# A change to a kernel

A Trainium2 kernel in raw Bass. Each change is traced through the code before it is run; then its result is given, and at the end why.

## The inputs

From the reference program:

~~~python
kernel_name = 'mk_prb_d1_jaxref_r8_21e11b'
~~~

The reference program's inputs, by name, type and shape:

~~~text
L0_attn_x: float32 [8, 512, 128]
L0_attn_Wq: float32 [128, 128]
L0_attn_Wk: float32 [128, 128]
L0_attn_Wv: float32 [128, 128]
L0_attn_Wb: float32 [16, 128]
L0_attn_bb: float32 [16]
L0_attn_Wo: float32 [128, 128]
L0_attn_bo: float32 [128]
L0_attn_scale: float32 [128]
L0_ffn_g1: float32 [128]
L0_ffn_g2: float32 [128]
L0_ffn_wq: float32 [128, 1024]
L0_ffn_wk: float32 [128, 256]
L0_ffn_wv: float32 [128, 256]
L0_ffn_wo: float32 [1024, 128]
L0_ffn_router_w: float32 [128, 8]
L0_ffn_router_b: float32 [8]
L0_ffn_w1: float32 [8, 128, 256]
L0_ffn_w2: float32 [8, 128, 256]
L0_ffn_w3: float32 [8, 256, 128]
~~~

## The kernel

This version passes the check below. Parts that the changes do not touch are left out, as marked.

~~~python
import concourse.bass as bass
from concourse import mybir
from contextlib import ExitStack
F32 = mybir.dt.float32
F32R = mybir.dt.float32r
I32 = mybir.dt.int32
BF16 = mybir.dt.bfloat16
U32 = mybir.dt.uint32
ALU = mybir.AluOpType
ACT = mybir.ActivationFunctionType
AX = mybir.AxisListType
B, T, D = 8, 512, 128
P = 128
NT = T // P
LH, LD = 16, 8
HQ, HKV, HD = 16, 4, 64
G = HQ // HKV
E, HID = 8, 256
CAP = (B * T) // 8
# ... lines 20 to 29 stand in the diff
for _n, _w in CONST:
    COFF[_n] = (_at, _w)
    _at += _w
NCONST = _at
# ... lines 34 to 40 left out
def body_steps():
    side = {n: [] for n in range(HQ)}
    def put(n, at, *steps):
        side[n] += [(at, st) for st in steps]
# ... lines 45 to 47 left out
        later, rel = (n + 1, rel) if n + 1 < HQ else (0, rel - 1)
# ... lines 49 to 76 left out
    put(6, 5, ("P2", -1, 0))
    put(7, 3, ("P3", -1, 0))
# ... lines 79 to 86 stand in the diff
    put(8, 3, ("LM", 1, 0))
    put(9, 1, ("LMR", 1, 0))
# ... lines 89 to 117 left out
    steps = []
# ... lines 119 to 127 left out
        for at, group in enumerate(main):
# ... lines 129 to 146 left out
        self.steps, self.at, self.total = {}, {}, {}
# ... lines 148 to 169 left out
        own = self.at[body].get((name, kind, rel, i))
        if own is not None:
            return self.base(b, body, name) + own
        before = {0: (-1,), 1: (0, 1), B - 1: (1,), B: (B - 1,), -1: ()}[body]
# ... lines 174 to 186 left out
        before = {0: -1, 1: 1, B - 1: 1, B: B - 1}.get(body)
# ... lines 188 to 193 left out
def attention_kernel(nc, x, w_lin, w_lout, w_att, w_out, w_up, w_down, w_router, g1, rows, consts, out):
    ctx = ExitStack()
    with ctx:
        def sb(name, shape, dt=F32):
            return ctx.enter_context(nc.sbuf_tensor(name, shape, dt))
        def sem(name):
            return ctx.enter_context(nc.semaphore(name))
        c_all = sb("c_all", [P, NCONST])
# ... lines 202 to 206 left out
        def const(name):
            a, w = COFF[name]
            return c_all[:, a:a + w]
        def row(name):
            a, w = ROFF[name]
            return rows_sb[:, a:a + w]
# ... lines 213 to 219 left out
        xt = sb("xt", [P, 2, NT, D])
        xn = sb("xn", [P, NT, D])
        xres = sb("xres", [P, NT, D])
        xg = sb("xg", [P, NT, D])
        sq = sb("sq", [P, NT, D])
        st = sb("st", [P, 10, NT])
        xgt = sq[:, :, :].rearrange("p n d -> p (n d)")
# ... lines 227 to 232 left out
        rot = sb("rot", [P, 2, T])
        r_a = sb("r_a", [P, 2, T])
        r_m = sb("r_m", [P, 2, T])
        r_sin = sb("r_sin", [P, 2, T])
        r_swap = sb("r_swap", [P, 2, T])
        row_h = sb("row_h", [P, 2, T], F32R)
        row_l = sb("row_l", [P, 2, T], F32R)
        qk_l = sb("qk_l", [P, 2, T])
# ... lines 241 to 243 left out
        beta_w = sb("beta_w", [P, T])
        vT, z_w, rden_w = r_m[:, 1, :], r_a[:, 0, :], r_a[:, 1, :]
        rden_l = sb("rden_l", [P, NT, LH])
# ... lines 247 to 253 stand in the diff
        qs = sb("qs", [P, NQ, T], F32R)
        v1 = sb("v1", [P, NT * HKV, HD])
        half = sb("half", [P, NT])
        NPT = P * (NT * (NT + 1) // 2)
        NH = 4
# ... lines 259 to 261 left out
        p_area = sb("p_area", [P, NH * NPT])
        prob = p_area[:, :].rearrange("p (a n) -> p a n", a=NH)
        pt = sb("pt", [P, NH, NPT])
# ... lines 265 to 271 stand in the diff
        mi = sb("mi", [P, NT])
        eq = sb("eq", [P, NT, E])
# ... lines 274 to 278 left out
        emi = sb("emi", [P, NT, 2, E])
        tk = sb("tk", [P, 10, NT, 2])
# ... lines 281 to 317 stand in the diff
        s_ed = sem("s_ed")
        s_ea = sem("s_ea")
# ... lines 320 to 345 left out
        s_wr = sem("s_wr")
        s_tr = sem("s_tr")
# ... lines 348 to 355 stand in the diff
        s_top = sem("s_top")
        s_share = sem("s_share")
        s_pick = sem("s_pick")
        s_rk = sem("s_rk")
# ... lines 360 to 375 stand in the diff
        s_ehc = sem("s_ehc")
        s_ehp = sem("s_ehp")
        s_ehg = sem("s_ehg")
        s_eht = sem("s_eht")
# ... lines 380 to 396 stand in the diff
        POFF = [sum(T - P * i for i in range(j)) for j in range(NT)]
        QOFF = [sum(P * (i + 1) for i in range(qt)) for qt in range(NT)]
# ... lines 399 to 402 left out
        def bcast(ap, n):
            return ap.unsqueeze(2).to_broadcast([ap.shape[0], ap.shape[1], n])
        def tile(ap, n):
            return ap[:, n * P:(n + 1) * P]
# ... lines 407 to 419 left out
        def in_rows(b, rel, kind, i, earlier=0):
# ... lines 421 to 432 left out
        def _(sp):
# ... lines 434 to 442 left out
            sp.dma_start(xt[:, 1], xv[1]).then_inc(s_x[1], 16)
            def body(b, which):
                def at(name, kind, rel, i):
                    return order.value(b, which, name, kind, rel, i)
                for kind, rel, i in order.steps[which]:
# ... lines 448 to 452 left out
                    elif kind in ("Q", "K"):
# ... lines 454 to 456 left out
                        for to in range(0, P, HD // 2):
                            of = to ^ (HD // 2)
                            sp.dma_start(r_swap[to:to + HD // 2, r, :], r_sin[of:of + HD // 2, r, :]).then_inc(done, 16)
# ... lines 460 to 468 left out
                    elif kind == "KL":
                        sp.wait_ge(s_low, at("low", kind, rel, i))
                        r = turn_of("K", i)
                        done, _ = in_rows(b, rel, "K", i)
                        for a in range(2):
                            for to in (0, HD):
# ... lines 475 to 537 stand in the diff
                own = pool_own[0]
                for kind, rel, i in order.steps[which]:
                    if kind in ("QR", "KR"):
                        when(pool, *own)
                        own = (s_rot, at("rot", kind, rel, i))
                        pool.wait_ge(s_ed, at("ed", kind[0], rel, i))
# ... lines 544 to 549 stand in the diff
                        r, k = before(pair, 1, HQ // 2)
                        when(pool, s_fill, at("fill", "RR", rel + r, k))
                        nc.gpsimd.tensor_copy(rden_q[:, :, a, :],
                                              rden[:, i % NH, :].unsqueeze(2).to_broadcast([P, NT, HD])).then_inc(s_wr, 1)
                    if kind in ("LR", "ZB"):
# ... lines 555 to 562 left out
                        if kind == "LR":
                            dst = wide[:, :, :].rearrange("p n (h d) -> p n h d", h=LH)
                            part = zb[:, 0].unsqueeze(3).to_broadcast([P, NT, LH, LD])
                        else:
                            dst = wide[:, :, :].rearrange("p n (d h) -> p n d h", h=LH)
                            part = rden_l[:, :, :].unsqueeze(2).to_broadcast([P, NT, LD, LH])
                        nc.gpsimd.tensor_copy(dst, part).then_inc(s_wide, 1)
                    if kind == "LK":
                        pool.wait_ge(s_vrep, 16 * (b + 1))
                        pool.wait_ge(s_lphi, at("lphi", "LE", rel, 1))
                        nc.gpsimd.tensor_tensor(seen[:, i, :], seen[:, i, :], kl, ALU.mult).then_inc(s_kv, 1)
                    if kind in ("LO", "ZO"):
                        pool.wait_ge(s_scan, at("scan", {"LO": "LS", "ZO": "ZS"}[kind], rel, i))
                        mine = seen[:, i, :] if kind == "LO" else z_w
                        nc.gpsimd.tensor_tensor(mine, mine, ql, ALU.mult).then_inc(s_seen, 1)
                    if kind in ROOTS:
                        when(pool, *own)
                        own = (s_rstd, at("rstd", kind, rel, i))
                        pool.wait_ge(s_var, at("var", kind, rel, i))
                        a, o = ROOTS[kind]
# ... lines 583 to 603 stand in the diff
            def split_product(out_, lh, ll, rh, rl):
                nc.tensor.matmul(out_, lh, rh, start=True, stop=False)
                nc.tensor.matmul(out_, lh, rl, start=False, stop=False)
                return nc.tensor.matmul(out_, ll, rh, start=False, stop=True)
            def body(b, which):
                ring = order.ring(b, which)
                def at(name, kind, rel, i):
                    return order.value(b, which, name, kind, rel, i)
                for kind, rel, i in order.steps[which]:
# ... lines 613 to 627 left out
                    if kind == "M":
# ... lines 629 to 631 left out
                        if qt == 0:
                            pe.wait_ge(*in_rows(b, rel, "Q", n // 2))
                            pe.wait_ge(*in_rows(b, rel, "K", n // (2 * G)))
# ... lines 635 to 684 left out
                            last = nc.tensor.transpose(tile(bk, n), src[:, n, :], const("ident"))
# ... lines 686 to 711 left out
                            last = nc.tensor.transpose(tile(bk, n), wide[:, n, :], const("ident"))
# ... lines 713 to 732 left out
                    elif kind == "XF":
                        pe.wait_ge(s_xf, at("xf", "H1R", rel, 0))
                        for n in range(NT):
                            last = nc.tensor.transpose(tile(bk, n), xf[:, n, :], const("ident"))
# ... lines 737 to 748 left out
                            last = nc.tensor.matmul(dst, const("ones"), ohc[:, n, :, :].rearrange("p k e -> p (k e)"),
                                                    start=False, stop=True)
                        last.then_inc(s_fill, 1)
                    elif kind == "RK":
                        pe.wait_ge(s_pick, at("pick", "P3", rel, 0))
                        for n in range(NT):
                            dst = bk[:, n * E:(n + 1) * E]
                            nc.tensor.matmul(dst, const("upto"), pick[:, n, :], start=True, stop=False)
# ... lines 757 to 808 stand in the diff
            nc.scalar.activation(watt_h[:, 0:HQ * HD], watt[:, 0:HQ * HD], ACT.Copy, scale=HD ** -0.5)
            nc.scalar.activation(watt_h[:, HQ * HD:], watt[:, HQ * HD:], ACT.Copy)
            nc.scalar.activation(wlin_h[:, :], wlin[:, :], ACT.Copy).then_inc(s_wsplit, 1)
            def body(b, which):
                ring = order.ring(b, which)
                def at(name, kind, rel, i):
                    return order.value(b, which, name, kind, rel, i)
                def empty(dst, src, step):
                    act.wait_ge(s_fill, at("fill", *step))
                    nc.scalar.activation(dst, src, ACT.Copy).then_inc(s_ea, 1)
                for step in order.steps[which]:
# ... lines 820 to 860 left out
                    elif kind == "XH":
                        act.wait_ge(s_ea, at("ea", "XG", rel, 0))
                        nc.scalar.activation(xg_h[:, :], xgt[:, :], ACT.Copy).then_inc(s_hi, 1)
                    elif kind == "LW":
                        act.wait_ge(s_vst, 16 * (b + 1))
                        when(act, s_fill, at("fill", "CN", rel - 1, 0))
                        act.dma_start(lin_area[:, :], v_rows.rearrange("(h e) t -> h (e t)", e=LD)
                                      .unsqueeze(1).to_broadcast([LH, LD, LD * T])).then_inc(s_vrep, 16)
                    elif kind in ("QH", "KH"):
                        act.wait_ge(s_rot, at("rot", kind[0] + "R", rel, i))
# ... lines 871 to 874 left out
                        nc.scalar.activation(row_h[:, r, :], rot[:, r, :], ACT.Copy).then_inc(s_hi, 1)
                    elif kind == "XG":
                        act.wait_ge(s_fill, at("fill", *step))
                        nc.scalar.activation(xgt[:, :], bk[:, :], ACT.Copy, scale=g1_sb[:, :]).then_inc(s_ea, 1)
                    elif kind == "XR":
                        when(act, s_var, at("var", "H1S", -1, 0))
                        act.wait_ge(s_norm, at("norm", "LNR", rel, 0))
                        nc.scalar.activation(xres[:, :, :], xn[:, :, :], ACT.Copy).then_inc(s_res, 1)
# ... lines 883 to 885 left out
                    elif kind == "EE":
                        act.wait_ge(s_elu, at("elu", *step))
                        nc.scalar.activation(r_m[:, i, :], r_m[:, i, :], ACT.Exp).then_inc(s_eluexp, 1)
                    elif kind == "DX":
                        act.wait_ge(s_dif, at("dif", *step))
                        nc.scalar.activation(tk[:, 0, :, 1], tk[:, 0, :, 0], ACT.Exp).then_inc(s_dexp, 1)
            run_bodies(act, body)
# ... lines 893 to 919 stand in the diff
            links = [0]
            def setup(ins):
# ... lines 922 to 926 left out
            chained = [0]
            last_own = [(s_setup, 1)]
            def body(b, which):
                ring = order.ring(b, which)
                def at(name, kind, rel, i):
                    return order.value(b, which, name, kind, rel, i)
                def link(ins):
                    chained[0] += 1
                    ins.then_inc(s_chain, 1)
                    dve.wait_ge(s_chain, chained[0])
# ... lines 937 to 947 left out
                def root(of, rel, i):
                    dve.wait_ge(s_rstd, at("rstd", of, rel, i))
                    return bcast(st[:, ROOTS[of][1], :], D)
                own = last_own[0]
                for step in order.steps[which]:
                    kind, rel, i = step
                    bk = side_bank[ring[step][0]] if step in ring else None
                    if kind == "M":
                        n, qt = i
                        dve.wait_ge(s_sc, at("sc", *step))
                        v.tensor_reduce(negm[:, n % NH, qt:qt + 1], score_bank[scored(b, rel, n, qt)][:, 0:(qt + 1) * P],
                                        AX.X, ALU.max, negate=True).then_inc(s_mx, 1)
                        continue
                    if kind == "D":
                        dve.wait_ge(s_exp, at("exp", "X", rel, (i, NT - 1)))
                        v.reciprocal(rden[:, i % NH, :], den[:, i % NH, :]).then_inc(s_rden, 1)
                        continue
                    if kind == "V":
# ... lines 966 to 969 left out
                        v.tensor_tensor(oT[:, i % 2, :], bk[:, :], rden_t[:, :], ALU.mult).then_inc(s_ed, 1)
                        continue
                    if kind in ("LS", "ZS"):
# ... lines 973 to 976 left out
                        v.tensor_tensor_scan(mine, beta_w[:, :], seen[:, i, :] if kind == "LS" else kl, 0.0,
                                             ALU.mult, ALU.add).then_inc(s_scan, 1)
# ... lines 979 to 985 stand in the diff
                        dve.wait_ge(s_x[(b + rel) % 2], 16 * ((b + rel) // 2 + 1))
                        when(dve, s_res, at("res", "XR", rel - 1, 0))
# ... lines 988 to 994 left out
                    elif kind == "LNR":
                        v.tensor_tensor(xn[:, :, :], xn[:, :, :], root("LN", rel, i), ALU.mult).then_inc(s_norm, 1)
                        own = (s_norm, at("norm", *step))
                    elif kind == "LM":
                        link(v.tensor_tensor(st[:, 1, :], st[:, 3, :], st[:, 3, :], ALU.mult))
                        link(v.scalar_tensor_tensor(st[:, 1, :], st[:, 0, :], 1.0 / D, st[:, 1, :], ALU.mult, ALU.mult))
                        v.tensor_scalar(st[:, 4, :], st[:, 1, :], 1.0, EPS, ALU.mult, ALU.add).then_inc(s_var, 1)
                        own = (s_var, at("var", *step))
                    elif kind == "LMR":
                        if which == -1:
# ... lines 1005 to 1010 left out
                            v.tensor_tensor(wlin_l[:, :], wlin[:, :], wlin_h[:, :], ALU.subtract).then_inc(s_const, 1)
                        v.tensor_tensor(xg[:, :, :], xn[:, :, :], root("LM", rel, i), ALU.mult).then_inc(s_norm, 1)
# ... lines 1013 to 1061 left out
                    elif kind == "CN":
                        filled(step)
                        dve.wait_ge(s_ea, at("ea", "ZR", rel, 0))
                        v.tensor_tensor(atT[:, :], bk[:, :], rden_w, ALU.mult).then_inc(s_ed, 1)
# ... lines 1066 to 1081 left out
                    elif kind == "LYR":
                        v.tensor_tensor(yl[:, :, :], yl[:, :, :], xt[:, (b + rel) % 2], ALU.add).then_inc(s_la, 1)
                        own = (s_la, at("la", *step))
                    elif kind == "H1":
                        dve.wait_ge(s_wo, at("wo", "WO", rel, HQ // 2 - 1))
                        link(v.tensor_tensor(h1[:, :, :], xres[:, :, :],
                                             wo_bank[:, :].rearrange("p (n d) -> p n d", n=NT), ALU.add))
                        own = (s_chain, chained[0])
# ... lines 1090 to 1097 stand in the diff
                        filled(step)
                        r = turn_of(kind, i)
                        turn, name = before(PROJ.index(f"{kind}{i}"), 2, len(PROJ))
# ... lines 1101 to 1106 left out
                    elif kind in ("QL", "KL"):
                        dve.wait_ge(s_hi, at("hi", kind[0] + "H", rel, i))
                        r = turn_of(kind[0], i)
                        v.tensor_tensor(row_l[:, r, :], rot[:, r, :], row_h[:, r, :], ALU.subtract).then_inc(s_low, 1)
# ... lines 1111 to 1115 left out
                    if kind in ("LG", "G2"):
                        less = const("less").unsqueeze(1).to_broadcast([P, NT, E])
                        for k in (0,) if kind == "LG" else (1,):
# ... lines 1119 to 1123 left out
                            if k == 0:
                                v.scalar_tensor_tensor(lg[:, 1], oh[:, :, 0, :], -3.0e38, lg[:, 0], ALU.mult,
                                                       ALU.add).then_inc(s_top, 1)
# ... lines 1127 to 1129 left out
                    elif kind == "G3":
# ... lines 1131 to 1134 left out
                        v.tensor_tensor(carry[:, :, :], ohc[:, NT - 1], oh[:, NT - 1], ALU.add).then_inc(s_oh, 1)
                        v.tensor_tensor(tk[:, 0, :, 0], mx[:, 1, :], mx[:, 0, :], ALU.subtract).then_inc(s_dif, 1)
                        own = (s_dif, at("dif", "DX", rel, 0))
                    if kind == "PC":
# ... lines 1139 to 1141 left out
                        v.tensor_tensor(pos[:, :, 1, :], cnt[:, :, 1, :], pos[:, :, 0, :], ALU.add).then_inc(s_ed, 1)
                        own = (s_ed, at("ed", *step))
                    elif kind == "P2":
# ... lines 1145 to 1149 left out
                        iota = const("iota").unsqueeze(1).to_broadcast([P, NT, E])
# ... lines 1151 to 1156 left out
                    elif kind == "P3":
                        iota = const("iota").unsqueeze(1).to_broadcast([P, NT, E])
                        v.tensor_copy(pickc[:, 0], pcarry[:, :])
                        link(v.tensor_tensor(pick[:, :, :], iota, tk[:, 3, :, 0:1].to_broadcast([P, NT, E]), ALU.is_equal))
# ... lines 1161 to 1167 stand in the diff
                        fit = tk[:, 1]
                        dve.wait_ge(s_dexp, at("dexp", "DX", rel, 0))
                        link(v.tensor_scalar(tk[:, 5, :, 0], tk[:, 0, :, 1], 1.0, None, ALU.add))
# ... lines 1171 to 1174 left out
                        v.tensor_tensor(tk[:, 9, :, 0], tk[:, 7, :, 0], tk[:, 7, :, 1], ALU.add)
                        link(v.tensor_tensor(tk[:, 9, :, 1], tk[:, 8, :, 0], tk[:, 8, :, 1], ALU.add))
                        own = (s_chain, chained[0])
# ... lines 1178 to 1205 stand in the diff
            c3 = cmp[:, 0:E * B * NT].rearrange("p (e k) -> p e k", e=E)
            step(v.tensor_tensor(c3, bcast(total[:, 0], B * NT),
# ... lines 1208 to 1244 stand in the diff
    ang = np.arange(t, dtype=np.float32)[:, None] * inv.astype(np.float32)[None, :]
    ang = np.concatenate([ang, ang], axis=1)
    sign = np.concatenate([-np.ones(width // 2), np.ones(width // 2)]).astype(np.float32)
    cos, sin = np.cos(ang), np.sin(ang) * sign
    return np.tile(cos.T, (P // width, 1)), np.tile(sin.T, (P // width, 1))
def constants():
# ... lines 1251 to 1258 left out
    none = np.zeros((P, LH))
    c["pair_h"] = np.concatenate([c["pick_h"], none, none, c["pick_h"]], axis=1)
    c["iota"] = np.tile(np.arange(E), (P, 1))
# ... lines 1262 to 1267 stand in the diff
    return np.ascontiguousarray(np.concatenate([c[n] for n, _ in CONST], axis=1).astype(np.float32))
def kernel(**inputs):
    import numpy as np
# ... lines 1271 to 1295 left out
~~~

## The check

Each version is built for the chip and then run in the instruction-level simulator with its race detector on. The run must end, and the outputs must be finite and agree with the reference within bounds. A version can fail by a data race, a semaphore race, a deadlock, NaN or inf, wrong values, a read of memory that it has not written, or a refusal by the build. The simulator fills memory that was never written with NaN and refuses most reads of bytes that still belong to an earlier tile. The race detector takes semaphore waits and drains, with what follows from them, as order. Queue order serves between TensorE's matmuls and transposes, except in the row-tile case below; on another engine it does not order a compute instruction's write after an earlier compute instruction's read, whatever the distance. It also counts as data races, when nothing orders them, two engines on one PSUM bank and 32-partition quadrant, reads included; two matmuls from different row tiles of one tiling mode into one bank and quadrant; and two Pool instructions in which different Q7 cores both read or both write the same 16 partitions, the cores being counted from each operand's start partition. A wait on an engine's compute instruction covers its earlier compute instructions. Most reads of SBUF or PSUM bytes last written under another tensor's name are refused, padding included.

## Change 1, to the kernel above

~~~diff
--- before.py
+++ after.py
@@ -20,10 +20,17 @@
 SG = 4
 NS = -(-(B * NT + E - 1) // SG) * SG
 NG = NS // SG
+MOST = 2 * CAP // P
+REGION = [(E - 1) * MOST] + [e * MOST for e in range(E - 1)]
+SPARE = (E - 1) * MOST + B * NT
+NFILL, FILL = 15, 6
+W = 2 * D + 2
+RING = 4
 EPS = 1e-6
 LN_EPS = 1e-5
 CONST = [("ident", P), ("mask_qk", P), ("upto", P), ("ones", P), ("pick_h", LH),
-         ("pair_h", 64), ("iota", E), ("less", E), ("steps", B * NT), ("tiles", NS),
+         ("pair_h", 64), ("iota", E), ("less", E), ("steps", B * NT), ("tiles", NS), ("ids", B * NT),
+         ("region", E),
          ("cos_l", T), ("sin_l", T), ("cos_s", T), ("sin_s", T)]
 COFF = {}
 _at = 0
@@ -79,8 +86,8 @@
     put(7, 7, ("RA", -1, 0))
     put(8, 5, ("RK", -1, 0))
     put(9, 5, ("RB", -1, 0))
-    put(11, 5, ("RC", -1, 0))
     put(12, 3, ("R2", -1, 0))
+    put(13, 1, ("SC", -1, 0))
     put(6, 7, ("LNA", 1, 0))
     put(7, 5, ("LN", 1, 0))
     put(8, 1, ("LNR", 1, 0))
@@ -247,7 +254,7 @@
         h1 = sb("h1", [P, NT, D])
         atT = sb("atT", [P, T])
         yl = sb("yl", [P, NT, D])
-        ob = sb("ob", [P, NT, D])
+        row_out = sb("row_out", [P, NT, W])
         kh = sb("kh", [P, HKV, T], F32R)
         klo = sb("klo", [P, HKV, T], F32R)
         NQ = 8
@@ -265,7 +272,8 @@
         rden_q = sb("rden_q", [P, NT, 2, HD])
         rden_t = sb("rden_t", [P, T])
         oT = sb("oT", [P, 2, T])
-        xf = sb("xf", [P, NT, D])
+        xf, rest = row_out[:, :, 0:D], row_out[:, :, D:2 * D]
+        share, token = row_out[:, :, 2 * D], row_out[:, :, 2 * D + 1]
         xfT = atT
         lg = sb("lg", [P, 2, NT, E])
         mx = sb("mx", [P, 2, NT])
@@ -281,37 +289,29 @@
         pick = sb("pick", [P, NT, E])
         pickc = sb("pickc", [P, NT, E])
         pcarry = sb("pcarry", [P, E])
-        xf_all = p_area[:, 0:B * NT * D].rearrange("p (n d) -> p n d", d=D)
-        pick_all = sb("pick_all", [P, B * NT, E])
-        rank_all = sb("rank_all", [P, B * NT])
-        share_all = sb("share_all", [P, B * NT])
         total = sb("total", [P, 4, E])
-        slot_f = sb("slot_f", [P, B * NT])
-        slot = sb("slot", [P, B * NT], U32)
-        expert_f = sb("expert_f", [P, NS])
+        slot_f = sb("slot_f", [P, NT])
+        slot = sb("slot", [P, NT], U32)
+        expert_f = sb("expert_f", [P, 3, NS])
         expert = sb("expert", [P, NS], I32)
+        source = sb("source", [P, NS], I32)
         stage = p_area[:, :]
         watt, wlin = stage[:, 0:NW], stage[:, NW:NW + 5 * D + LH]
         wup = lin_area[:, :].rearrange("p (e n) -> p e n", e=E)
         wdown = pt[:, :, :].rearrange("p a n -> p (a n)")[:, 0:E * 2 * D].rearrange("p (e c n) -> p e c n", e=E, c=2)
         cmp = oT[:, :, :].rearrange("p a t -> p (a t)")
-        ob_zero = sb("ob_zero", [P, D])
-        xs, ys = xt[:, 0], yl
-        xsT = h1
-        eht = [xgt, atT[:, :]]
-        yg = [xn, xres]
-        ehc, ehp = (rest.rearrange("p a (k n) -> p (a k) n", n=HID) for rest in (r_a[:, :, :], r_m[:, :, :]))
-        ehg = qk_l[:, :, :].rearrange("p a (k n) -> p (a k) n", n=HID)
-        sorted_x = nc.dram_tensor("sorted_x", (NS * P, D), F32).ap()
-        sorted_y = nc.dram_tensor("sorted_y", (NS * P, D), F32).ap()
-        tokens_x = nc.dram_tensor("tokens_x", (B, P, NT * D), F32).ap()
+        empty_row = sb("empty_row", [P, W])
+        xs = [p_area[:, r * SG * W:(r + 1) * SG * W].rearrange("p (k w) -> p k w", w=W) for r in range(RING)]
+        xsT = [xn, xg]
+        ehc, ehp = (part[:, :, :].rearrange("p a (k n) -> p (a k) n", n=HID) for part in (r_a, r_m))
+        ehg = [part[:, :, :].rearrange("p a (k n) -> p (a k) n", n=HID) for part in (qk_l, rot)]
+        eht = [r_sin, r_swap]
+        sorted_rows = nc.dram_tensor("sorted_rows", (NFILL * FILL * P, W), F32).ap()
         v_rows = nc.dram_tensor("v_rows", (P, T), F32).ap()
-        partial = nc.dram_tensor("partial", (B, P, NT * D), F32).ap()
         bank = [ctx.enter_context(nc.psum_tensor(f"bank{i}", [P, 512], F32)) for i in range(8)]
         s_load = sem("s_load")
         s_late = sem("s_late")
         s_x = [sem("s_x0"), sem("s_x1")]
-        s_out = sem("s_out")
         s_wsplit = sem("s_wsplit")
         s_const = sem("s_const")
         s_fill = sem("s_fill")
@@ -348,8 +348,6 @@
         s_p = sem("s_p")
         s_wo = sem("s_wo")
         s_xf = sem("s_xf")
-        s_xfst = sem("s_xfst")
-        s_xfl = sem("s_xfl")
         s_oh = sem("s_oh")
         s_dif = sem("s_dif")
         s_dexp = sem("s_dexp")
@@ -360,16 +358,13 @@
         s_chain = sem("s_chain")
         s_half = sem("s_half")
         s_setup = sem("s_setup")
-        s_pe_end = sem("s_pe_end")
         s_act_end = sem("s_act_end")
-        s_dve_end = sem("s_dve_end")
         s_zero = sem("s_zero")
         s_tot = sem("s_tot")
-        s_slot = sem("s_slot")
         s_expert = sem("s_expert")
         s_scat = sem("s_scat")
         s_wexp = sem("s_wexp")
-        s_xs = sem("s_xs")
+        s_xs = [sem(f"s_xs{r}") for r in range(RING)]
         s_xst = sem("s_xst")
         s_xstc = sem("s_xstc")
         s_eup = sem("s_eup")
@@ -380,17 +375,11 @@
         s_ehtc = sem("s_ehtc")
         s_ey = sem("s_ey")
         s_ys = sem("s_ys")
-        s_yst = sem("s_yst")
-        s_ysfree = sem("s_ysfree")
-        s_yg = [sem("s_yg0"), sem("s_yg1")]
-        s_pin = sem("s_pin")
-        s_fin = sem("s_fin")
-        s_done = sem("s_done")
+        s_done = [sem(f"s_done{r}") for r in range(RING)]
         block = ctx.enter_context(nc.Block())
         xv = x.rearrange("b (n p) d -> b p n d", p=P)
-        sxv = sorted_x.rearrange("(i k p) d -> i p k d", k=SG, p=P)
-        syv = sorted_y.rearrange("(i k p) d -> i p k d", k=SG, p=P)
-        ov = out.rearrange("b (n p) d -> b p n d", p=P)
+        blocks = sorted_rows.rearrange("(t p) w -> t p w", p=P)
+        out_rows = out.rearrange("b t d -> (b t) d")
         NLOAD, NLATE = 5, 3
         order = Order()
         WQ, WK, WV = 0, 1024, 1280
@@ -475,63 +464,37 @@
                                 of = slice(a * HD, (a + 1) * HD)
                                 sp.dma_start(kh[to:to + HD, 2 * i + a, :].bitcast(F32), row_h[of, r, :].bitcast(F32)).then_inc(done, 16)
                                 sp.dma_start(klo[to:to + HD, 2 * i + a, :].bitcast(F32), row_l[of, r, :].bitcast(F32)).then_inc(done, 16)
-                    elif kind == "LG":
-                        sp.wait_ge(s_xf, at("xf", "H1R", rel, 0))
-                        sp.dma_start(tokens_x[b - 1], xf[:, :, :].rearrange("p n d -> p (n d)")).then_inc(s_xfst, 16)
-                    elif kind == "R2":
-                        sp.wait_ge(s_rk, at("rk", "R2", rel, 0))
-                        sp.dma_start(partial[b - 1], ob[:, :, :].rearrange("p n d -> p (n d)")).then_inc(s_out, 16)
                     elif kind == "LYR" and b + 2 < B:
                         sp.wait_ge(s_la, at("la", "LYR", rel, 0))
                         sp.dma_start(xt[:, b % 2], xv[b + 2]).then_inc(s_x[b % 2], 16)
                     elif kind == "LY" and b == B - 1:
                         sp.wait_ge(s_fill, at("fill", "CN", rel, 0))
                         sp.dma_start(wup[:, :, :], w_up).then_inc(s_wexp, 16)
+                    elif kind == "H1" and which == B:
+                        sp.wait_ge(s_wo, at("wo", "WO", rel, HQ // 2 - 1))
+                        sp.dma_start(wdown[:, :, :, :], w_down.rearrange("e (c p) n -> p e c n", p=P)).then_inc(s_wexp, 16)
             run_bodies(sp, body)
-            sp.wait_ge(s_pe_end, 1)
-            sp.wait_ge(s_xfst, 16 * B)
-            sp.dma_start(xf_all[:, :, :].rearrange("p (b n) d -> p b (n d)", b=B),
-                         tokens_x.rearrange("b p m -> p b m")).then_inc(s_xfl, 16)
-            sp.dma_start(wdown[:, :, :, :], w_down.rearrange("e (c p) n -> p e c n", p=P)).then_inc(s_wexp, 16)
-            sp.nop().then_inc(s_ysfree, 1)
             sp.wait_ge(s_scat, 16 * B * NT)
-            sp.dma_start(xs, sxv[0]).then_inc(s_xs, 16)
-            sp.wait_ge(s_xst, 1)
-            sp.dma_start(xs, sxv[1]).then_inc(s_xs, 16)
-            with sp.Fori(1, NG - 1) as i:
-                sp.wait_ge(s_xst, i + 1)
-                sp.dma_start(xs, sxv[i + 1]).then_inc(s_xs, 16)
-                sp.wait_ge(s_ys, i)
-                sp.dma_start(syv[i - 1], ys[:, :, :]).then_inc(s_yst, 16)
-                sp.wait_ge(s_yst, 16 * i)
-                sp.nop().then_inc(s_ysfree, 1)
-            for i in (NG - 1, NG):
-                sp.wait_ge(s_ys, i)
-                sp.dma_start(syv[i - 1], ys[:, :, :]).then_inc(s_yst, 16)
-                if i < NG:
-                    sp.wait_ge(s_yst, 16 * i)
-                    sp.nop().then_inc(s_ysfree, 1)
-            sp.wait_ge(s_out, 16 * B)
-            sp.dma_start(ob[:, :, :].rearrange("p n d -> p (n d)"), partial[0]).then_inc(s_pin, 16)
-            with sp.Fori(1, B) as i:
-                sp.wait_ge(s_fin, i)
-                sp.dma_start(ov[i - 1], ob[:, :, :]).then_inc(s_done, 16)
-                sp.wait_ge(s_done, 16 * i)
-                sp.dma_start(ob[:, :, :].rearrange("p n d -> p (n d)"), partial[i]).then_inc(s_pin, 16)
-            sp.wait_ge(s_fin, B)
-            sp.dma_start(ov[B - 1], ob[:, :, :]).then_inc(s_done, 16)
-            sp.wait_ge(s_done, 16 * B)
+            sp.wait_ge(s_expert, 1)
+            for i in range(NG):
+                if i >= RING:
+                    sp.wait_ge(s_done[i % RING], 16 * SG * (i // RING))
+                for k in range(SG):
+                    at_ = sp.value_load(source[0:1, i * SG + k:i * SG + k + 1], min_val=0, max_val=SPARE)
+                    sp.dma_start(xs[i % RING][:, k, :], blocks[bass.ds(at_, 1)].rearrange("t p w -> p (t w)"))\
+                        .then_inc(s_xs[i % RING], 16)
+            for r in range(RING):
+                sp.wait_ge(s_done[r], 16 * SG * len(range(r, NG, RING)))
         ROOTS = {"LN": (2, 3), "LM": (4, 5), "H1S": (6, 7), "LYS": (8, 9)}
         @block.gpsimd
         def _(pool):
             nc.gpsimd.memset(half[:, :], -0.5).then_inc(s_half, 1)
             pool.wait_ge(s_half, 1)
-            nc.gpsimd.memset(ob_zero[:, :], 0.0).then_inc(s_half, 1)
+            nc.gpsimd.memset(empty_row[:, :], 0.0).then_inc(s_half, 1)
             pool.wait_ge(s_half, 2)
-            for i in range(NS // SG):
-                pool.dma_start(sxv[i].rearrange("p k d -> p k d"),
-                               ob_zero[:, :].unsqueeze(1).to_broadcast([P, SG, D])).then_inc(s_zero, 16)
-            pool_own = [(s_half, 2)]
+            nc.gpsimd.memset(empty_row[:, 2 * D + 1:2 * D + 2].bitcast(U32), B * T).then_inc(s_half, 1)
+            pool.wait_ge(s_half, 3)
+            pool_own = [(s_half, 3)]
             def body(b, which):
                 def at(name, kind, rel, i):
                     return order.value(b, which, name, kind, rel, i)
@@ -544,6 +507,15 @@
                         pool.wait_ge(*swapped(b, rel, kind[0], i))
                         r = turn_of(kind[0], i)
                         nc.gpsimd.tensor_tensor(rot[:, r, :], rot[:, r, :], r_swap[:, r, :], ALU.add).then_inc(s_rot, 1)
+                    if kind == "D" and which == 0 and 1 <= i <= NFILL:
+                        pool.dma_start(blocks[(i - 1) * FILL:i * FILL].rearrange("t p w -> p t w"),
+                                       empty_row[:, :].unsqueeze(1).to_broadcast([P, FILL, W])).then_inc(s_zero, 16)
+                    if kind == "SC":
+                        pool.wait_ge(s_zero, 16 * NFILL)
+                        pool.wait_ge(s_rk, at("rk", "R2", rel, 0))
+                        for n in range(NT):
+                            pool.indirect_dma_start(sorted_rows[:, :], bass.IndirectOffsetOnAxis(ap=slot[:, n:n + 1], axis=0),
+                                                    row_out[:, n, :], None).then_inc(s_scat, 16)
                     if kind == "D":
                         pool.wait_ge(s_rden, at("rden", kind, rel, i))
                         pair, a = i // 2, i % 2
@@ -583,21 +555,13 @@
                         nc.gpsimd.tensor_tensor(st[:, o, :], st[:, a, :], half[:, :], ALU.pow).then_inc(s_rstd, 1)
                 pool_own[0] = own
             run_bodies(pool, body)
-            pool.wait_ge(s_zero, 16 * (NS // SG))
-            pool.wait_ge(s_slot, 1)
-            pool.wait_ge(s_xfl, 16)
-            for t in range(B * NT):
-                pool.indirect_dma_start(sorted_x[:, :], bass.IndirectOffsetOnAxis(ap=slot[:, t:t + 1], axis=0),
-                                        xf_all[:, t, :], None).then_inc(s_scat, 16)
-            pool.wait_ge(s_yst, 16 * (NS // SG))
-            for i in range(B):
-                if i >= 2:
-                    pool.wait_ge(s_fin, i - 1)
-                for n in range(NT):
-                    t = i * NT + n
-                    pool.indirect_dma_start(yg[i % 2][:, n, :], None, sorted_y[:, :],
-                                            bass.IndirectOffsetOnAxis(ap=slot[:, t:t + 1], axis=0))\
-                        .then_inc(s_yg[i % 2], 16)
+            for i in range(NG):
+                for k in range(SG):
+                    pool.wait_ge(s_ys, i * SG + k + 1)
+                    row_ = xs[i % RING]
+                    pool.indirect_dma_start(out_rows, bass.IndirectOffsetOnAxis(
+                        ap=row_[:, k, 2 * D + 1:2 * D + 2].bitcast(U32), axis=0),
+                        row_[:, k, D:2 * D], None, bounds_check=B * T - 1, oob_is_err=False).then_inc(s_done[i % RING], 16)
         @block.tensor
         def _(pe):
             pe.wait_ge(s_load, 16 * NLOAD)
@@ -757,52 +721,64 @@
                             last = nc.tensor.matmul(dst, const("ones"), pickc[:, n, :], start=False, stop=True)
                         last.then_inc(s_fill, 1)
             run_bodies(pe, body)
-            pe.nop().then_inc(s_pe_end, 1)
+            pe.wait_ge(s_pick, B)
+            nc.tensor.matmul(bank[0][:, 0:E], const("ones"), pcarry[:, :], start=True, stop=True).then_inc(s_tot, 1)
             pe.wait_ge(s_act_end, 1)
-            pe.wait_ge(s_dve_end, 1)
-            nc.tensor.matmul(bank[0][:, 0:E], const("ones"), pcarry[:, :], start=True, stop=True).then_inc(s_tot, 1)
+            pe.wait_ge(s_expert, 1)
             pe.wait_ge(s_wexp, 32)
-            pe.wait_ge(s_expert, 1)
+            expert_of = {}
+            def name_experts(i):
+                for k in range(SG):
+                    expert_of[i, k] = pe.value_load(expert[0:1, i * SG + k:i * SG + k + 1], min_val=0, max_val=E - 1)
             def turn_tokens(i):
-                pe.wait_ge(s_xs, 16 * i + 16)
+                pe.wait_ge(s_xs[i % RING], 16 * SG * (i // RING + 1))
+                if i > 0:
+                    pe.wait_ge(s_xstc, i)
                 for k in range(SG):
-                    last = nc.tensor.transpose(tile(bank[0], k), xs[:, k, :], const("ident"))
+                    last = nc.tensor.transpose(tile(bank[0], k), xs[i % RING][:, k, 0:D], const("ident"))
                 last.then_inc(s_xst, 1)
             def factors(i):
                 pe.wait_ge(s_xstc, i + 1)
                 for k in range(SG):
-                    e = pe.value_load(expert[0:1, bass.ds(i * SG + k, 1)], min_val=0, max_val=E - 1)
-                    nc.tensor.matmul(bank[1 + k][:, :], xsT[:, k, :],
-                                     wup[:, bass.ds(e, 1), :].rearrange("p e n -> p (e n)"),
+                    if i > 0:
+                        pe.wait_ge(s_ehp, (i - 1) * SG + k + 1)
+                    nc.tensor.matmul(bank[1 + k][:, :], xsT[i % 2][:, k, :],
+                                     wup[:, bass.ds(expert_of[i, k], 1), :].rearrange("p e n -> p (e n)"),
                                      start=True, stop=True).then_inc(s_eup, 1)
             def turn_hidden(i):
                 for k in range(SG):
                     pe.wait_ge(s_ehg, i * SG + k + 1)
+                    if i > 0 and k % 2 == 0:
+                        pe.wait_ge(s_ehtc, (i - 1) * 2 + k // 2 + 1)
                     for c in range(2):
                         last = nc.tensor.transpose(bank[5 + k // 2][:, (k % 2) * HID + c * P:(k % 2) * HID + (c + 1) * P],
-                                                   ehg[:, k, c * P:(c + 1) * P], const("ident"))
+                                                   ehg[i % 2][:, k, c * P:(c + 1) * P], const("ident"))
                     if k % 2 == 1:
                         last.then_inc(s_eht, 1)
             def outputs(i):
+                if i > 0:
+                    pe.wait_ge(s_ys, SG * i)
                 for k in range(SG):
-                    e = pe.value_load(expert[0:1, bass.ds(i * SG + k, 1)], min_val=0, max_val=E - 1)
                     pe.wait_ge(s_ehtc, i * 2 + k // 2 + 1)
                     for c in range(2):
                         o = (k % 2) * HID + c * P
-                        last = nc.tensor.matmul(tile(bank[7], k), eht[k // 2][:, o:o + P],
-                                                wdown[:, bass.ds(e, 1), c, :].rearrange("p e n -> p (e n)"),
+                        last = nc.tensor.matmul(tile(bank[7], k), eht[i % 2][:, k // 2, o:o + P],
+                                                wdown[:, bass.ds(expert_of[i, k], 1), c, :].rearrange("p e n -> p (e n)"),
                                                 start=(c == 0), stop=(c == 1))
                 last.then_inc(s_ey, 1)
+            name_experts(0)
             turn_tokens(0)
-            factors(0)
-            with pe.Fori(1, NG) as i:
-                turn_tokens(i)
-                turn_hidden(i - 1)
-                factors(i)
-                outputs(i - 1)
-            turn_hidden(NG - 1)
-            pe.wait_ge(s_ys, NG - 1)
-            outputs(NG - 1)
+            for i in range(NG + 2):
+                if i < NG:
+                    factors(i)
+                if i + 1 < NG:
+                    name_experts(i + 1)
+                if 1 <= i <= NG:
+                    turn_hidden(i - 1)
+                if i + 1 < NG:
+                    turn_tokens(i + 1)
+                if i >= 2:
+                    outputs(i - 2)
         @block.scalar
         def _(act):
             act.wait_ge(s_load, 16 * NLOAD)
@@ -893,27 +869,28 @@
             act.nop().then_inc(s_act_end, 1)
             def tokens(i):
                 act.wait_ge(s_xst, i + 1)
-                nc.scalar.activation(xsT[:, :, :], bank[0][:, :].rearrange("p (k t) -> p k t", k=SG), ACT.Copy)\
+                if i >= 2:
+                    act.wait_ge(s_eup, (i - 1) * SG)
+                nc.scalar.activation(xsT[i % 2][:, :, :], bank[0][:, :].rearrange("p (k t) -> p k t", k=SG), ACT.Copy)\
                     .then_inc(s_xstc, 1)
-            def gelus(i):
+            def first_factor(i, k):
+                act.wait_ge(s_eup, i * SG + k + 1)
+                nc.scalar.activation(ehc[:, k, :], bank[1 + k][:, 0:HID], ACT.Copy).then_inc(s_ehc, 1)
+            def gelu(i, k):
+                act.wait_ge(s_ehp, i * SG + k + 1)
+                if i >= 2:
+                    act.wait_ge(s_eht, (i - 2) * 2 + k // 2 + 1)
+                nc.scalar.activation(ehg[i % 2][:, k, :], ehp[:, k, :], ACT.Gelu).then_inc(s_ehg, 1)
+            tokens(0)
+            for i in range(NG):
+                first_factor(i, 0)
+                first_factor(i, 1)
                 for k in range(SG):
-                    act.wait_ge(s_eup, i * SG + k + 1)
-                    nc.scalar.activation(ehc[:, k, :], bank[1 + k][:, 0:HID], ACT.Copy).then_inc(s_ehc, 1)
-                for k in range(SG):
-                    act.wait_ge(s_ehp, i * SG + k + 1)
-                    nc.scalar.activation(ehg[:, k, :], ehp[:, k, :], ACT.Gelu).then_inc(s_ehg, 1)
-            def keep_outputs(i):
-                act.wait_ge(s_ey, i + 1)
-                act.wait_ge(s_ysfree, i + 1)
-                nc.scalar.activation(ys[:, :, :], bank[7][:, :].rearrange("p (k d) -> p k d", k=SG), ACT.Copy)\
-                    .then_inc(s_ys, 1)
-            tokens(0)
-            gelus(0)
-            with act.Fori(1, NG) as i:
-                tokens(i)
-                gelus(i)
-                keep_outputs(i - 1)
-            keep_outputs(NG - 1)
+                    gelu(i, k)
+                    if k + 2 < SG:
+                        first_factor(i, k + 2)
+                if i + 1 < NG:
+                    tokens(i + 1)
         @block.vector
         def _(dve):
             v = nc.vector
@@ -979,7 +956,7 @@
                         continue
                     if kind in ("LNA", "LN", "LNR", "LM", "LMR", "XN", "XL", "BL", "BE", "LP", "LA", "LE", "ZD", "CN", "LY", "LYS",
                                 "LYM", "LYR", "H1", "H1S", "H1R", "LG", "G2", "G3", "PC", "P2", "P3", "RA", "RK", "RB",
-                                "RC", "R2", "Q", "QL", "K", "KL"):
+                                "R2", "Q", "QL", "K", "KL"):
                         dve.wait_ge(*own)
                     if kind == "LNA":
                         x_b = xt[:, (b + rel) % 2]
@@ -1090,8 +1067,10 @@
                     elif kind == "H1S":
                         own = mean_square(h1[:, :, :], step, EPS)
                     elif kind == "H1R":
-                        link(v.tensor_tensor(xf[:, :, :], h1[:, :, :], root("H1S", rel, i), ALU.mult))
-                        v.tensor_tensor(xf[:, :, :], xf[:, :, :], row("g2").unsqueeze(1).to_broadcast([P, NT, D]),
+                        if b + rel > 0:
+                            dve.wait_ge(s_scat, 16 * NT * (b + rel))
+                        link(v.tensor_tensor(xf, h1[:, :, :], root("H1S", rel, i), ALU.mult))
+                        v.tensor_tensor(xf, xf, row("g2").unsqueeze(1).to_broadcast([P, NT, D]),
                                         ALU.mult).then_inc(s_xf, 1)
                         own = (s_xf, at("xf", *step))
                     elif kind in ("Q", "K"):
@@ -1161,7 +1140,6 @@
                         link(v.tensor_tensor(pickc[:, 1], pcarry[:, :], pick[:, 0], ALU.add))
                         for n in range(2, NT):
                             link(v.tensor_tensor(pickc[:, n], pickc[:, n - 1], pick[:, n - 1], ALU.add))
-                        v.tensor_tensor(pick_all[:, bass.ds(b * NT - NT, NT), :], pick[:, :, :], pick[:, :, :], ALU.max)
                         v.tensor_tensor(pcarry[:, :], pickc[:, NT - 1], pick[:, NT - 1], ALU.add).then_inc(s_pick, 1)
                         own = (s_pick, at("pick", *step))
                     elif kind == "RA":
@@ -1178,28 +1156,26 @@
                     elif kind == "RK":
                         filled(step)
                         emptied(v.tensor_tensor(eq[:, :, :], bk[:, 0:NT * E].rearrange("p (n e) -> p n e", n=NT),
-                                                pick[:, :, :], ALU.mult), step)
-                        v.tensor_reduce(rank_all[:, bass.ds(b * NT - NT, NT)], eq[:, :, :], AX.X, ALU.add)
-                        v.tensor_tensor(share_all[:, bass.ds(b * NT - NT, NT)], tk[:, 9, :, 0], tk[:, 9, :, 0], ALU.max)\
-                            .then_inc(s_share, 1)
+                                                const("region").unsqueeze(1).to_broadcast([P, NT, E]), ALU.add), step)
+                        link(v.tensor_tensor(eq[:, :, :], eq[:, :, :], pick[:, :, :], ALU.mult))
+                        link(v.tensor_reduce(slot_f[:, :], eq[:, :, :], AX.X, ALU.add))
+                        v.tensor_scalar(slot[:, :], slot_f[:, :], -1.0, None, ALU.add)
+                        a = COFF["ids"][0] + (b + rel) * NT
+                        v.tensor_copy(token.bitcast(U32), c_all[:, a:a + NT])
+                        v.tensor_copy(share, tk[:, 9, :, 0]).then_inc(s_share, 1)
                         own = (s_share, at("share", *step))
                     elif kind == "RB":
-                        dve.wait_ge(s_xfst, 16 * b)
-                        link(v.tensor_tensor(xf[:, :, :], xf[:, :, :], tk[:, 9, :, 1:2].to_broadcast([P, NT, D]), ALU.mult))
-                        own = (s_chain, chained[0])
-                    elif kind == "RC":
-                        link(v.tensor_tensor(h1[:, :, :], xf[:, :, :], h1[:, :, :], ALU.add))
+                        for n in range(NT):
+                            last = v.scalar_tensor_tensor(rest[:, n, :], xf[:, n, :], tk[:, 9, n, 1:2], h1[:, n, :],
+                                                          ALU.mult, ALU.add)
+                        link(last)
                         own = (s_chain, chained[0])
                     elif kind == "R2":
-                        if b > 1:
-                            dve.wait_ge(s_out, 16 * (b - 1))
-                        v.tensor_tensor(ob[:, :, :], yl[:, :, :], h1[:, :, :], ALU.add)\
+                        v.tensor_tensor(rest, yl[:, :, :], rest, ALU.add)\
                             .then_inc(s_rk, 1)
                         own = (s_rk, at("rk", *step))
                 last_own[0] = own
             run_bodies(dve, body)
-            dve.wait_ge(s_rk, B)
-            v.nop().then_inc(s_dve_end, 1)
             step = setup
             dve.wait_ge(s_tot, 1)
             step(v.tensor_copy(total[:, 0], bank[0][:, 0:E]))
@@ -1208,37 +1184,45 @@
                                  const("steps").unsqueeze(1).to_broadcast([P, E, B * NT]), ALU.is_gt))
             step(v.tensor_reduce(total[:, 1], c3, AX.X, ALU.add))
             step(v.tensor_tensor_scan(total[:, 2], const("ones")[:, 0:E], total[:, 1], 0.0, ALU.mult, ALU.add))
-            step(v.tensor_tensor(total[:, 3], total[:, 2], total[:, 1], ALU.subtract))
-            step(v.tensor_scalar(total[:, 3], total[:, 3], float(P), -1.0, ALU.mult, ALU.add))
-            c3 = cmp[:, 0:E * B * NT].rearrange("p (t e) -> p t e", e=E)
-            step(v.tensor_tensor(c3, pick_all[:, :, :], total[:, 3].unsqueeze(1).to_broadcast([P, B * NT, E]), ALU.mult))
-            step(v.tensor_reduce(slot_f[:, :], c3, AX.X, ALU.add))
-            step(v.tensor_tensor(slot_f[:, :], slot_f[:, :], rank_all[:, :], ALU.add))
-            v.tensor_copy(slot[:, :], slot_f[:, :]).then_inc(s_slot, 1)
-            dve.wait_ge(s_slot, 1)
+            step(v.scalar_tensor_tensor(total[:, 3], const("region"), 1.0 / P, total[:, 2], ALU.mult, ALU.subtract))
+            step(v.tensor_tensor(total[:, 3], total[:, 3], total[:, 1], ALU.add))
             c3 = cmp[:, 0:E * NS].rearrange("p (t e) -> p t e", e=E)
             step(v.tensor_tensor(c3, bcast(const("tiles"), E), total[:, 2].unsqueeze(1).to_broadcast([P, NS, E]), ALU.is_ge))
-            step(v.tensor_reduce(expert_f[:, :], c3, AX.X, ALU.add))
-            v.tensor_scalar(expert[:, :], expert_f[:, :], float(E - 1), None, ALU.min).then_inc(s_expert, 1)
+            step(v.tensor_reduce(expert_f[:, 0], c3, AX.X, ALU.add))
+            v.tensor_scalar(expert[:, :], expert_f[:, 0], float(E - 1), None, ALU.min)
+            step(v.tensor_tensor(c3, bcast(expert_f[:, 0], E), const("iota").unsqueeze(1).to_broadcast([P, NS, E]),
+                                 ALU.is_equal))
+            step(v.tensor_tensor(c3, c3, total[:, 3].unsqueeze(1).to_broadcast([P, NS, E]), ALU.mult))
+            step(v.tensor_reduce(expert_f[:, 1], c3, AX.X, ALU.add))
+            step(v.tensor_scalar(expert_f[:, 2], expert_f[:, 0], float(E), float(2 * SPARE), ALU.is_ge, ALU.mult))
+            step(v.tensor_tensor(expert_f[:, 1], expert_f[:, 1], expert_f[:, 2], ALU.add))
+            step(v.tensor_tensor(expert_f[:, 1], expert_f[:, 1], const("tiles"), ALU.add))
+            v.tensor_scalar(source[:, :], expert_f[:, 1], float(SPARE), None, ALU.min).then_inc(s_expert, 1)
             def products(i):
                 for k in range(SG):
                     dve.wait_ge(s_ehc, i * SG + k + 1)
+                    if i > 0:
+                        dve.wait_ge(s_ehg, (i - 1) * SG + k + 1)
                     v.tensor_tensor(ehp[:, k, :], bank[1 + k][:, HID:2 * HID], ehc[:, k, :], ALU.mult).then_inc(s_ehp, 1)
             def turned_hidden(i):
                 for k in range(SG // 2):
                     dve.wait_ge(s_eht, i * 2 + k + 1)
-                    v.tensor_copy(eht[k], bank[5 + k][:, :]).then_inc(s_ehtc, 1)
-            products(0)
-            with dve.Fori(1, NG) as i:
-                turned_hidden(i - 1)
-                products(i)
-            turned_hidden(NG - 1)
-            for i in range(B):
-                dve.wait_ge(s_yg[i % 2], 16 * NT * (i // 2 + 1))
-                step(v.tensor_tensor(yg[i % 2][:, :, :], yg[i % 2][:, :, :],
-                                     bcast(share_all[:, i * NT:(i + 1) * NT], D), ALU.mult))
-                dve.wait_ge(s_pin, 16 * (i + 1))
-                v.tensor_tensor(ob[:, :, :], ob[:, :, :], yg[i % 2][:, :, :], ALU.add).then_inc(s_fin, 1)
+                    if i >= 2:
+                        dve.wait_ge(s_ey, i - 1)
+                    v.tensor_copy(eht[i % 2][:, k, :], bank[5 + k][:, :]).then_inc(s_ehtc, 1)
+            def rows_out(i):
+                dve.wait_ge(s_ey, i + 1)
+                for k in range(SG):
+                    row_ = xs[i % RING][:, k, :]
+                    v.scalar_tensor_tensor(row_[:, D:2 * D], tile(bank[7], k), row_[:, 2 * D:2 * D + 1], row_[:, D:2 * D],
+                                           ALU.mult, ALU.add).then_inc(s_ys, 1)
+            for i in range(NG + 2):
+                if i < NG:
+                    products(i)
+                if 1 <= i <= NG:
+                    turned_hidden(i - 1)
+                if i >= 2:
+                    rows_out(i - 2)
 def _rope(width, t):
     import numpy as np
     inv = (1.0 / (np.float32(10000.0) ** (np.arange(0, width, 2, dtype=np.float32) / np.float32(width))))
@@ -1262,6 +1246,8 @@
     c["less"] = c["iota"] - E
     c["steps"] = np.tile(np.arange(B * NT) * P, (P, 1))
     c["tiles"] = np.tile(np.arange(NS), (P, 1))
+    c["ids"] = np.arange(B * NT)[None, :] * P + i[:, None]
+    c["region"] = np.tile(np.array(REGION) * P, (P, 1))
     c["cos_l"], c["sin_l"] = _rope(LD, T)
     c["cos_s"], c["sin_s"] = _rope(HD, T)
     c["sin_s"] = -c["sin_s"]
~~~

### Trace

1. The hunks, in order.
 - Constants: MOST = 8, REGION = [56, 0, 8, ..., 48], SPARE = 56 + 32 = 88, 15 × 6 = 90 fill tiles, W = 258, RING = 4; new constant columns `ids`, `region`.
 - Steps: RC goes, SC arrives at head 13.
 - Buffers: `row_out` replaces `ob` and `xf`; `xs` are views of `p_area`; `xsT`, `ehg`, `eht` become pairs indexed by `i % 2`; `sorted_rows` in DRAM; the `*_all` buffers go.
 - Semaphores: `s_xs` and `s_done` become four each; about a dozen others go.
 - SP: early `wdown` load, then unrolled ring loads by `source`.
 - Pool: sentinel row, fills at D, SC scatter, final scatter to `out_rows`.
 - PE, ACT, DVE: expert loop unrolled and pipelined; RK, RB, R2 build the row; the tail computes `source`.

2. Space. `row_out` is 4128 bytes per partition, against 4096 for `ob` plus `xf`. `empty_row` adds 520. The constants and `source` add 320, and `expert_f` adds 320. The removed `*_all` buffers take 1280 away and the slots 224. The net is a decrease. `xs` uses 4·4·258 = 4128 floats of `p_area`, which has 4·1280 = 5120. It fits.

3. Is b a Python number, as `if b + rel > 0` and `c_all[:, a:a + NT]` need? `s_x[(b + rel) % 2]` indexes a Python list in the passing code, so it is.

4. Row contents. H1R writes columns 0:128, RB and R2 write 128:256, and RK writes 256 and 257. All 258 are written before SC. SC waits for `s_rk` of R2, and that wait covers the earlier DVE writes of `slot`, `share` and `token`. For the next batch j, H1R waits `16 * NT * (b + rel)` = 64j before writing; batch j's own scatters cannot have been issued yet, so only earlier ones meet the count. RK's rewrite of `slot` comes later on DVE. Closed.

5. RK arithmetic. `bk + region`, times `pick`, summed, minus 1, gives region row plus rank − 1, the old `-1.0` having served the same inclusive rank. The first write of `eq` goes through `emptied`, whose body is left out; the old next line, `tensor_reduce(rank_all..., eq...)`, already read `eq` straight after it. The later in-place product and reduction are linked. RB issues four products into disjoint rows and links the last, before R2 reads them.

6. Fill. DMAs for i = 1..15 cover tiles 0..89. SC waits 16·15 = 240. Does body 0 hold D for every i up to 15? The placement of D is left out. If D(15) fell in the next body the wait would never be met. This cannot be settled from the printed lines. The sentinel id 4096 is written after `s_half` reaches 2, and fills start after 3.

7. Tail values. `total[2]` is the inclusive tile sum, and `total[3]` is region tile − `total[2]` + `total[1]`, that is, region minus exclusive start. With `tiles` added, tile t maps to its place. Beyond the last tile, `expert_f[0]` is 8, no iota equals it, 176 is added and min gives 88, a filled spare tile. Expert 0 has 32 tiles, 56..87; the others have 8 each, that is 2·CAP rows. The routing lines that cap the counts are partly left out. Each `step` waits, so `c3` is reused in order.

8. `matmul(bank[0]...)` now precedes the wait on `s_act_end`, and `s_dve_end` is gone. Could bank 0 still be read? XF, the logits and the counts are all consumed before P3, which `s_pick` = 8 covers; scores of the last batch are consumed before WO, hence before H1 and P3. Only the RK side bank may still be under a DVE read, since RK follows P3. If that bank were bank 0, it would be a race; the side-bank assignment is left out. The later writes of banks 1..7 follow `s_act_end` and `s_expert`.

9. Aliases. `wdown` overwrites `pt` after the last WO, and earlier PE reads are covered by that wait. `xs` overwrites `p_area` after `s_expert`, which follows `s_tot` and so all PE body work. `xn`, `xg`, `r_a`, `r_m`, `qk_l`, `rot`, `r_sin`, `r_swap` are first rewritten beyond `s_expert`, reached through PE increments. `cmp` in `oT` follows `s_tot`. Closed.

10. Ring trips. i = 0: four loads on `s_xs[0]`, PE waits 64. i = 4: SP waits `s_done[0]` ≥ 64, PE waits 128. i = 8: SP waits 128. Final waits are 192, 192, 128, 128 for 3, 3, 2, 2 trips. The second round's increments come only after `s_done`, which follows `s_ys`, `s_ey` and PE's first wait, so no increment fills another wait early. As the Trainium skill's DMA page says, only the full count means landed, and every wait here is for a total. DVE reads and pool DMA reads of a slot both precede `s_done`.

11. Expert loop hazards. Bank 0: `s_xstc` ≥ i before the next transposes. Banks 1..4: `s_ehp` of i−1; DVE reads its half only after `s_ehc`, so ACT and DVE never share a bank. Banks 5, 6: `s_ehtc` of i−1. Bank 7: `s_ys` ≥ 4i. `xsT[i % 2]`: `s_eup` ≥ 4(i−1). `ehc`: next `s_eup` follows `s_ehp`. `ehp`: `s_ehg`. `ehg`: `s_eht` of i−2. `eht`: `s_ey` ≥ i−1. All counts agree.

12. Deadlock by hand. PE i=2 runs factors(2), turn_hidden(1), turn_tokens(3), outputs(0). DVE i=2 runs products(2), turned_hidden(1), rows_out(0), needing only those and ACT's `s_ehc` and `s_ehg`. PE i=3 wants xs for group 4, which needs `s_done[0]`, from rows_out(0), from outputs(0) in PE i=2. Middle i=6: group 7 needs slot 3, rows_out(3), outputs(3) in PE i=5. At the end, i=10 runs turn_hidden(9), outputs(8) and i=11 outputs(9); DVE matches. ACT's tokens(i+1) waits on turn_tokens(i+1), issued in PE trip i. No cycle.

13. Operands. `rows_out` has one PSUM input, a legal `[P, 1]` scalar and an identical in-place output. The size-1 `ds` merge over `(t w)` has a precedent in `wdown[:, bass.ds(e, 1), c, :]`, also not contiguous. Out rows: `ids` is 128·column + partition if the hidden `i` is the partition index, matching `(n p)`; padding 4096 exceeds `bounds_check` 4095 and is dropped. Each token has one row, so outputs are all written. Forty `value_load`s each on PE and SP are live briefly; whether registers suffice is not shown.

14. No printed line gives a fault. The riskiest new access is the early write of bank 0, closed by `s_pick` for all but RK's hidden bank; D's placement and register use are among the other open points. The reuse of `xs` is closed by `s_done`. The forecast is a pass.

Verdict before the run: it passes the check (chance of passing: 73 in 100).

### Result

The version passed the check. It also gave the right result on a Trainium2 chip.

## Why change 1 passed

A near version read memory that it had not written, or went out of bounds:

~~~text
RuntimeError: Attempt to read data for sbuf tensor row_out (id: 43) accessed memory that's partially uninitialized
~~~

From that version to this one:

~~~diff
--- before.py
+++ after.py
@@ -25,5 +25,5 @@
 SPARE = (E - 1) * MOST + B * NT
 NFILL, FILL = 15, 6
-W = 2 * D + 4
+W = 2 * D + 2
 RING = 4
 EPS = 1e-6
~~~

The place most easily broken is the scattered row. SC sends whole rows, `row_out[:, n, :]`, so each of the `W` columns must have a writer. `W = 2 * D + 2` is 258, and the writers cover exactly that: `xf` takes columns 0 to 127, `rest` 128 to 255, `share` 256 and `token` 257. H1R, RB, R2 and RK write them, and SC waits for `s_rk` of R2, after those DVE writes.

The near version differs only in `W = 2 * D + 4`, 260 columns. `row_out` is allocated with `W`, but its four views do not depend on it, so columns 258 and 259 have no printed writer. The message names `row_out` and says partially uninitialized; it does not name the instruction. The scatter is likely the reader, as the printed access that takes the full width. `empty_row` does not show this fault, because its memset covers `empty_row[:, :]` at any width.

The rule is the check's: a version can fail by a read of memory that it has not written. No run shows what a chip would do with the two extra columns (not run). By the printed code their contents would go into `sorted_rows` and back to `xs`, where later computation uses only columns 0 to 257.

The trace in hindsight. The forecast was right. Step 4 decided it: "All 258 are written before SC" is the fact that the near version breaks, although step 14 ranked the bank 0 write as riskier. Steps 6, 7, 8 and 13 rested partly on left-out lines: the placement of D, the routing caps, RK's side bank, the hidden `i` and the register count. The pass settles them for this build and these inputs: the 15 fills complete, bank 0 raises no conflict, the registers suffice, and the scattered ids give the right output.

To carry over. When several tensors are packed into one row that a DMA moves whole, add up the columns the views write and compare the sum with the allocated row width.
